# A change to a kernel

A Trainium2 kernel in Tile for eight cores. Each change is traced through the code before it is run; then its result is given, and at the end why.

## The inputs

From the reference program:

~~~python
kernel_name = 'mk_adj_resnorm_d2_adj_r2_90cfc2'
~~~

The reference program's inputs, by name, type and shape, before any split over the cores:

~~~text
x: bfloat16 [4096, 128]
adj: bfloat16 [4096, 4096]
L0_gnn_x2: bfloat16 [4096, 128]
L0_gnn_eps1: bfloat16 [1]
L0_gnn_eps2: bfloat16 [1]
L0_gnn_W1: bfloat16 [3, 128, 128]
L0_gnn_b1: bfloat16 [3, 128]
L0_gnn_W2: bfloat16 [3, 128, 128]
L0_gnn_b2: bfloat16 [3, 128]
L0_gnn_Wm: bfloat16 [128, 256]
L0_gnn_bm: bfloat16 [128]
L1_gnn_gcn_w: bfloat16 [128, 128]
L1_gnn_gcn_b: bfloat16 [128]
L1_gnn_ln_g: bfloat16 [128]
L1_gnn_ln_b: bfloat16 [128]
L1_gnn_w_in: bfloat16 [128, 512]
L1_gnn_conv_w: bfloat16 [256, 4]
L1_gnn_conv_b: bfloat16 [256]
L1_gnn_w_xp: bfloat16 [256, 40]
L1_gnn_w_dt: bfloat16 [8, 256]
L1_gnn_b_dt: bfloat16 [256]
L1_gnn_A_log: bfloat16 [256, 16]
L1_gnn_D_skip: bfloat16 [256]
L1_gnn_w_out: bfloat16 [256, 128]
~~~

## The kernel

This version passes the check below. Lines that stand in the diff are not repeated here, as marked.

~~~python
from contextlib import ExitStack
import concourse.bass as bass
from concourse import mybir
from concourse.masks import make_identity
BF = mybir.dt.bfloat16
F32 = mybir.dt.float32
AF = mybir.ActivationFunctionType
ALU = mybir.AluOpType
GROUP = [list(range(8))]
N = 4096
KB = 32
NS = 2
W = 259
OD, EV = 2, 131
EPS = 1e-5
def input_shard_spec():
    return {}
def kernel(tc, ins, outs):
    nc = tc.nc
    out = outs[0]
# ... lines 21 to 32 stand in the diff
        def mm(o, l, r, st=True, sp=True):
            nc.tensor.matmul(o, l, r, start=st, stop=sp)
# ... lines 35 to 41 stand in the diff
                nc.sync.dma_start(
# ... lines 43 to 59 stand in the diff
        ident = cst.tile([128, 128], BF, name="ident")
        make_identity(nc, ident[:])
        gd = nc.gpsimd.dma_start
        w_nat = cst.tile([128, 8, 128], BF, name="w_nat")
# ... lines 64 to 111 stand in the diff
        nc.vector.memset(epsc[:], EPS)
# ... lines 113 to 120 stand in the diff
        cas = [cst.tile([128, 514], BF, name=f"cas{i}") for i in range(4)]
        for c in cas:
            nc.vector.memset(c[:, 0:1], 0.0)
            nc.vector.memset(c[:, 513:514], 0.0)
        xs_dt = [cst.tile([128, 8, 128], BF, name=f"xsdt{j}") for j in range(NS)]
        for t in xs_dt:
# ... lines 127 to 146 stand in the diff
        rsel = cst.tile([128, 2, 4, 128], BF, name="rsel")
        a_sc = cst.tile([128, 4], F32, name="a_sc")
        lng = cst.tile([128, 2], F32, name="lng")
        dsk = cst.tile([128, 2], F32, name="dsk")
        cw = cst.tile([128, 2, 4], F32, name="cw")
        diag = cst.tile([128, 4, 2, 128], BF, name="diag")
        w_k = cst.tile([128, 4, 2, 128], BF, name="w_k")
# ... lines 154 to 203 stand in the diff
            for i, src in enumerate(srcs):
                st = wk.tile([128, 6], F32, name="st")
                nc.vector.bn_stats(st[:], src)
                nc.vector.bn_aggr(mv[:, i, :], st[:])
            lv = wk.tile([128, n, 1], F32, name="lv")
            nc.scalar.activation(lv[:], mv[:, :, 1:2], AF.Ln, bias=epsc[:])
            nc.scalar.activation(lv[:], lv[:], AF.Exp, scale=-0.5)
            for i in range(n):
                nc.vector.tensor_scalar(dsts[i], srcs[i], mv[:, i, 0:1], lv[:, i, :], ALU.subtract, ALU.mult)
        def l1_products(i, j):
# ... lines 214 to 257 stand in the diff
            pre = wk.tile([128, 128], F32, name="pre")
            nc.vector.tensor_tensor(pre[:], pl[:], xb[:, j, two, :], ALU.add)
            layer_norm([pre[:]], [x_new[:, j, two, :]])
            dst = x_all[:, j * 8:(j + 1) * 8, two, :]
            with tc.collective(replica_groups=GROUP, shared_outs=[dst], sems=1) as cc:
# ... lines 263 to 319 stand in the diff
            nc.vector.tensor_scalar(h[:], hn[:], lng[:, 0:1], lng[:, 1:2], ALU.mult, ALU.add)
# ... lines 321 to 326 stand in the diff
                for e in range(2):
                    mm(px[:, a, e, :], brow[:, OFF_CB + a * 128:OFF_CB + (a + 1) * 128], ones[:, 0:128], True, False)
# ... lines 329 to 445 stand in the diff
                (sem,) = cc.sems
# ... lines 447 to 452 stand in the diff
            po = ps.tile([128, 2, 128], F32, name="po", tag="c", bufs=2)
# ... lines 454 to 475 stand in the diff
~~~

## The check

Each version is built for the chip and then run in the instruction-level simulator with its race detector on. The run must end, and the outputs must be finite and agree with the reference within bounds. A version can fail by a data race, a semaphore race, a deadlock, NaN or inf, wrong values, a read of memory that it has not written, or a refusal by the build. The simulator fills memory that was never written with NaN and refuses most reads of bytes that still belong to an earlier tile. Tile gives a tile its slot at its first write; tiles of one tag take their slots in the order in which the code first writes them, while other ready work may be reordered; a deadlock over slots is found when the kernel is built.

## Change 1, to the kernel above

~~~diff
--- before.py
+++ after.py
@@ -21,12 +21,14 @@
     pid_s = nc.sync.partition_id()
     pid_v = nc.vector.partition_id()
     pid_g = nc.gpsimd.partition_id()
+    ET = mybir.EngineType
     with (
         tc.tile_pool(name="cst", bufs=1) as cst,
         tc.tile_pool(name="big", bufs=1) as big,
         tc.tile_pool(name="wk", bufs=2) as wk,
         tc.tile_pool(name="ps", bufs=1, space=bass.MemoryType.PSUM) as ps,
         ExitStack() as late,
+        tc.manual_schedule(engines={ET.PE, ET.Activation, ET.DVE, ET.Pool, ET.SP}),
     ):
         early = ExitStack()
         st1 = early.enter_context(tc.tile_pool(name="st1", bufs=1))
@@ -35,7 +37,7 @@
         nc.scalar.preload_act_table_set("natural_log_exp_and_others")
         adj = ins["adj"]
         adj_v = adj[:, :].rearrange("(b p two) k -> b two p k", p=128, two=2)
-        adj_n = [st1.tile([128, N], BF, name="adjn", bufs=3) for _ in range(2 * NS)]
+        adj_n = [st1.tile([128, N], BF, name="adjn", bufs=4) for _ in range(2 * NS)]
         def load_adj(i, pieces):
             w = N // pieces
             for c in range(pieces):
@@ -43,17 +45,21 @@
                     out=adj_n[i][:, c * w:(c + 1) * w],
                     in_=adj_v[bass.ds(pid_s + (i // 2) * 8, 1), i % 2, :, c * w:(c + 1) * w].rearrange("u p k -> (u p) k"),
                 )
+        xr = cst.tile([128, NS, 2, 128], BF, name="xr")
+        x2r = st1.tile([128, NS, 2, 128], BF, name="x2r")
+        for t, name in ((xr, "x"), (x2r, "L0_gnn_x2")):
+            for j in range(NS):
+                nc.sync.dma_start(
+                    out=t[:, j],
+                    in_=ins[name][:, :].rearrange("(b p two) f -> b p two f", p=128, two=2)[bass.ds(pid_s + j * 8, 1)].rearrange("u p two f -> (u p) two f"),
+                )
         xk = st1.tile([128, 16, 2, 128], BF, name="xk")
         x2k = st1.tile([128, 16, 2, 128], BF, name="x2k")
         halo = st1.tile([6, N], BF, name="halo")
-        xr = cst.tile([128, NS, 2, 128], BF, name="xr")
-        x_v = ins["x"][:, :].rearrange("(b p two) f -> p b two f", p=128, two=2)
         load_adj(0, 4)
-        nc.sync.dma_start(out=xk[:], in_=x_v)
-        nc.sync.dma_start(out=x2k[:], in_=ins["L0_gnn_x2"][:, :].rearrange("(b p two) f -> p b two f", p=128, two=2))
-        load_adj(1, 1)
-        load_adj(2, 1)
-        load_adj(3, 1)
+        load_adj(1, 2)
+        load_adj(2, 2)
+        load_adj(3, 2)
         wrap = nc.sync.snap((pid_s * 256 + (N - 3)) % N)
         nc.sync.dma_start(out=halo[0:3, :], in_=adj[bass.ds(wrap, 3), :])
         nc.sync.dma_start(out=halo[3:6, :], in_=adj[bass.ds(pid_s * 256 + 2045, 3), :])
@@ -64,48 +70,52 @@
         for t, name in enumerate(("L0_gnn_W1", "L0_gnn_W2")):
             gd(out=w_nat[:, 3 * t:3 * t + 3, :], in_=ins[name][:, :, :].rearrange("l o f -> o l f"))
         gd(out=w_nat[:, 6:8, :], in_=ins["L0_gnn_Wm"][:, :].rearrange("o (t f) -> o t f", t=2))
-        OFF_B1, OFF_B2, OFF_BM, OFF_GB, OFF_CB, OFF_DT = 0, 384, 768, 896, 1024, 1280
-        brow = cst.tile([128, 1536], BF, name="brow")
+        for t, src in ((xk, xr), (x2k, x2r)):
+            dst = t[:].rearrange("p (j r) two f -> p j r (two f)", j=NS)
+            with tc.collective(replica_groups=GROUP, shared_outs=[dst], sems=1) as cc:
+                (sem,) = cc.sems
+                inc = cc.remote_dma_broadcast_einops(
+                    dst, src[:].rearrange("p j two f -> p j (two f)"), remote_sem=sem, repeat="R p j f -> S p j R f")
+                cc.wait_inc(sem, inc, acquire=[dst])
+        bcol_b = cst.tile([128, 9], BF, name="bcol_b")
+        for t, name in enumerate(("L0_gnn_eps1", "L0_gnn_eps2")):
+            gd(out=bcol_b[:, 6 + t:7 + t], in_=ins[name][:].rearrange("(u o) -> u o", u=1).to_broadcast([128, 1]))
+        for t, name in enumerate(("L0_gnn_b1", "L0_gnn_b2")):
+            gd(out=bcol_b[:, 3 * t:3 * t + 3], in_=ins[name][:, :].rearrange("l o -> o l"))
+        bm_b = cst.tile([128, 128], BF, name="bm_b")
+        gd(out=bm_b[:], in_=ins["L0_gnn_bm"][:].rearrange("(u o) -> u o", u=1).to_broadcast([128, 128]))
+        gd(out=bcol_b[:, 8:9], in_=ins["L1_gnn_gcn_b"][:].rearrange("(p o) -> p o", o=1))
+        OFF_CB, OFF_DT = 0, 256
+        brow = cst.tile([128, 512], BF, name="brow")
         nc.vector.memset(brow[:], 0.0)
-        for o, n, name in ((OFF_B1, 384, "L0_gnn_b1"), (OFF_B2, 384, "L0_gnn_b2")):
-            gd(out=brow[0:1, o:o + n], in_=ins[name][:, :].rearrange("(u l) o -> u (l o)", u=1))
-        eps_b = cst.tile([128, 2], BF, name="eps_b")
-        for t, name in enumerate(("L0_gnn_eps1", "L0_gnn_eps2")):
-            gd(out=eps_b[:, t:t + 1], in_=ins[name][:].rearrange("(u o) -> u o", u=1).to_broadcast([128, 1]))
-        for j in range(NS):
-            nc.sync.dma_start(
-                out=xr[:, j, :, :],
-                in_=ins["x"][:, :].rearrange("(b p two) f -> b p two f", p=128, two=2)[bass.ds(pid_s + j * 8, 1)].rearrange("u p two f -> (u p) two f"),
-            )
-        for o, n, name in ((OFF_BM, 128, "L0_gnn_bm"), (OFF_GB, 128, "L1_gnn_gcn_b"), (OFF_CB, 256, "L1_gnn_conv_b"), (OFF_DT, 256, "L1_gnn_b_dt")):
-            gd(out=brow[0:1, o:o + n], in_=ins[name][:].rearrange("(u o) -> u o", u=1))
-        gcn_w = cst.tile([128, 128], BF, name="gcn_w")
-        gd(out=gcn_w[:], in_=ins["L1_gnn_gcn_w"][:, :])
-        lng_b = cst.tile([128, 2], BF, name="lng_b")
-        for t, name in enumerate(("L1_gnn_ln_g", "L1_gnn_ln_b")):
-            gd(out=lng_b[:, t:t + 1], in_=ins[name][:].rearrange("(p o) -> p o", o=1))
+        w_xp = cst.tile([128, 2, 40], BF, name="w_xp")
+        gd(out=w_xp[:], in_=ins["L1_gnn_w_xp"][:, :].rearrange("(a p) k -> p a k", p=128))
         w_in = cst.tile([128, 512], BF, name="w_in")
         gd(out=w_in[:], in_=ins["L1_gnn_w_in"][:, :])
+        def late_weights():
+            gd(out=cw_b[:], in_=ins["L1_gnn_conv_w"][:, :].rearrange("(a p) k -> p a k", p=128))
+            gd(out=w_dt[:], in_=ins["L1_gnn_w_dt"][:, :])
+            alog_v = ins["L1_gnn_A_log"][:, :].rearrange("(a c h d) n -> c (d n) a h", a=2, c=8, h=2)
+            for a in range(2):
+                gd(out=alog_b[:, 2 * a:2 * a + 2], in_=alog_v[bass.ds(pid_g, 1), :, a, :].rearrange("u p h -> (u p) h"))
+            for o, name in ((OFF_CB, "L1_gnn_conv_b"), (OFF_DT, "L1_gnn_b_dt")):
+                gd(out=brow[0:1, o:o + 256], in_=ins[name][:].rearrange("(u o) -> u o", u=1))
+            gd(out=gcn_w[:], in_=ins["L1_gnn_gcn_w"][:, :])
+            for t, name in enumerate(("L1_gnn_ln_g", "L1_gnn_ln_b")):
+                gd(out=lng_b[:, t:t + 1], in_=ins[name][:].rearrange("(p o) -> p o", o=1))
+            gd(out=dsk_b[:], in_=ins["L1_gnn_D_skip"][:].rearrange("(a p) -> p a", p=128))
+            gd(out=w_out[:], in_=ins["L1_gnn_w_out"][:, :].rearrange("(a p) o -> p a o", p=128))
         cw_b = cst.tile([128, 2, 4], BF, name="cw_b")
-        gd(out=cw_b[:], in_=ins["L1_gnn_conv_w"][:, :].rearrange("(a p) k -> p a k", p=128))
-        w_xp = cst.tile([128, 2, 40], BF, name="w_xp")
-        gd(out=w_xp[:], in_=ins["L1_gnn_w_xp"][:, :].rearrange("(a p) k -> p a k", p=128))
         w_dt = cst.tile([8, 256], BF, name="w_dt")
-        gd(out=w_dt[:], in_=ins["L1_gnn_w_dt"][:, :])
+        alog_b = cst.tile([128, 4], BF, name="alog_b")
+        gcn_w = cst.tile([128, 128], BF, name="gcn_w")
+        lng_b = cst.tile([128, 2], BF, name="lng_b")
         dsk_b = cst.tile([128, 2], BF, name="dsk_b")
-        gd(out=dsk_b[:], in_=ins["L1_gnn_D_skip"][:].rearrange("(a p) -> p a", p=128))
         w_out = cst.tile([128, 2, 128], BF, name="w_out")
-        gd(out=w_out[:], in_=ins["L1_gnn_w_out"][:, :].rearrange("(a p) o -> p a o", p=128))
-        alog_b = cst.tile([128, 4], BF, name="alog_b")
-        alog_v = ins["L1_gnn_A_log"][:, :].rearrange("(a c h d) n -> c (d n) a h", a=2, c=8, h=2)
-        for a in range(2):
-            gd(out=alog_b[:, 2 * a:2 * a + 2], in_=alog_v[bass.ds(pid_g, 1), :, a, :].rearrange("u p h -> (u p) h"))
-        ones = cst.tile([128, W], BF, name="ones")
+        ones = cst.tile([128, 256], BF, name="ones")
         nc.vector.memset(ones[:], 1.0)
         mean_m = cst.tile([128, 128], BF, name="mean_m")
         nc.vector.memset(mean_m[:], 1.0 / 128)
-        cen_m = cst.tile([128, 128], BF, name="cen_m")
-        nc.vector.tensor_tensor(cen_m[:], ident[:], mean_m[:], ALU.subtract)
         eighth = cst.tile([128, 128], BF, name="eighth")
         nc.vector.memset(eighth[:], 0.125)
         epsc = cst.tile([128, 1], F32, name="epsc")
@@ -113,8 +123,6 @@
         hmask = cst.tile([128, 8], F32, name="hmask")
         nc.vector.memset(hmask[:], 1.0)
         nc.vector.memset(hmask[:, 0:1], 0.0)
-        hm = cst.tile([128, 1], F32, name="hm")
-        nc.vector.tensor_copy(hm[:], hmask[:, bass.ds(pid_v, 1)])
         states = [cst.tile([128, 2 + NS * 1024], BF, name=f"state{q}") for q in range(4)]
         for q in range(4):
             nc.vector.memset(states[q][:, 0:2], 0.0)
@@ -127,20 +135,23 @@
             nc.vector.memset(t[64:128].rearrange("p r m -> p (r m)"), 0.0)
         xs_du = [cst.tile([32, 8, 256], BF, name=f"xsdu{j}") for j in range(NS)]
         bcs = [cst.tile([128, 4, 8, 128], BF, name=f"bcs{j}") for j in range(NS)]
+        hm = cst.tile([128, 1], F32, name="hm")
+        cen_m = cst.tile([128, 128], BF, name="cen_m")
         w_t = cst.tile([128, 8, 128], BF, name="w_t")
-        twoeps = cst.tile([128, 2], F32, name="twoeps")
-        xb = cst.tile([128, NS, 2, 128], F32, name="xb")
+        bcol = cst.tile([128, 9], F32, name="bcol")
+        xb = cst.tile([128, NS, 2, 128], BF, name="xb")
         def setup_l0():
-            nc.vector.tensor_scalar(twoeps[:], eps_b[:], 2.0, None, ALU.add)
+            nc.vector.tensor_copy(hm[:], hmask[:, bass.ds(pid_v, 1)])
+            nc.vector.tensor_tensor(cen_m[:], ident[:], mean_m[:], ALU.subtract)
             pt = ps.tile([128, 8, 128], BF, name="pt", tag="c", bufs=2)
             for i in range(8):
                 nc.tensor.transpose(pt[:, i, :], w_nat[:, i, :], ident[:])
             nc.scalar.copy(w_t[:], pt[:])
+        def setup_cols():
+            nc.vector.tensor_copy(bcol[:], bcol_b[:])
+            nc.vector.tensor_scalar(bcol[:, 6:8], bcol[:, 6:8], 2.0, None, ALU.add)
         def setup_res():
-            bm_ps = ps.tile([128, 128], F32, name="bm_ps", tag="c", bufs=2)
-            mm(bm_ps[:], ones[:, 0:128], brow[:, OFF_BM:OFF_BM + 128])
-            for j in range(NS):
-                nc.vector.tensor_tensor(xb[:, j], xr[:, j], bm_ps[:].unsqueeze(1).to_broadcast([128, 2, 128]), ALU.add)
+            nc.vector.tensor_tensor(xb[:], xr[:], bm_b[:].unsqueeze(1).unsqueeze(1).to_broadcast([128, NS, 2, 128]), ALU.add)
         e0 = cst.tile([128, 4, 128], BF, name="e0")
         e1 = cst.tile([128, 4, 128], BF, name="e1")
         es = cst.tile([128, 4, 128], BF, name="es")
@@ -154,50 +165,55 @@
         xdt_t = cst.tile([8, 2, 128], BF, name="xdt_t")
         w_c = cst.tile([128, 2, 256], BF, name="w_c")
         w_bc = cst.tile([128, 2, 2, 128], BF, name="w_bc")
-        def setup_l1():
-            nc.vector.tensor_copy(lng[:], lng_b[:])
-            nc.vector.tensor_copy(dsk[:], dsk_b[:])
-            nc.vector.tensor_copy(cw[:], cw_b[:])
-            for k in range(4):
-                for a in range(2):
-                    nc.vector.tensor_scalar(diag[:, k, a, :], ident[:], cw[:, a, k:k + 1], None, ALU.mult)
-            for k in range(4):
-                pk = ps.tile([128, 2, 128], F32, name="pk", tag="c", bufs=2)
-                for a in range(2):
-                    mm(pk[:, a, :], ones[:, 0:128], diag[:, k, a, :])
-                nc.vector.tensor_tensor(w_k[:, k, :, :], pk[:], w_in[:, 0:256].rearrange("p (a c) -> p a c", a=2), ALU.mult)
-            pt = ps.tile([8, 2, 128], BF, name="pt8", tag="c", bufs=2)
-            for a in range(2):
-                nc.tensor.transpose(pt[:, a, :], w_xp[:, a, 0:8], ident[:])
-            nc.vector.tensor_copy(xdt_t[:], pt[:])
-            pk = ps.tile([128, 2, 256], F32, name="pk2", tag="c", bufs=2)
-            for a in range(2):
-                mm(pk[:, a, :], xdt_t[:, a, :], w_dt[:])
-            nc.vector.tensor_copy(w_c[:], pk[:])
+        def setup_bc():
             for t in range(2):
                 for a in range(2):
                     nc.gpsimd.tensor_copy(
                         w_bc[:, a, t, :].rearrange("p (d n) -> p d n", n=16),
                         w_xp[:, a, 8 + 16 * t:24 + 16 * t].unsqueeze(1).to_broadcast([128, 8, 16]),
                     )
-        def setup_scan():
-            nc.scalar.activation(a_sc[:], alog_b[:], AF.Exp)
-            nc.vector.tensor_scalar(a_sc[:], a_sc[:], -1.0, None, ALU.mult)
+        def setup_sel():
             for t, e in ((0, e0), (1, e1)):
                 nc.gpsimd.tensor_copy(
                     e[:].rearrange("p (a h) (d n) -> p a (h d) n", a=2, n=16),
                     ident[:, 0:64].rearrange("p (a e c) -> p e a c", a=2, e=2)[:, t].unsqueeze(3).to_broadcast([128, 2, 16, 16]),
                 )
             nc.gpsimd.tensor_add(es[:], e0[:], e1[:])
-            for t, e in ((0, e0), (1, e1)):
-                pt = ps.tile([128, 4, 128], BF, name="pt", tag="c", bufs=2)
-                for q in range(4):
-                    nc.tensor.transpose(pt[:, q, :], e[:, q, :], ident[:])
-                nc.vector.tensor_copy(rsel[:, t, :, :], pt[:])
+        def setup_diag():
+            nc.vector.tensor_copy(cw[:], cw_b[:])
+            for k in range(4):
+                for a in range(2):
+                    nc.vector.tensor_scalar(diag[:, k, a, :], ident[:], cw[:, a, k:k + 1], None, ALU.mult)
+        def setup_wk(k):
+            pk = ps.tile([128, 2, 128], F32, name="pk", tag="c", bufs=2)
+            for a in range(2):
+                mm(pk[:, a, :], ones[:, 0:128], diag[:, k, a, :])
+            nc.vector.tensor_tensor(w_k[:, k, :, :], pk[:], w_in[:, 0:256].rearrange("p (a c) -> p a c", a=2), ALU.mult)
+        def setup_wc1():
+            pt = ps.tile([8, 2, 128], BF, name="pt8", tag="c", bufs=2)
+            for a in range(2):
+                nc.tensor.transpose(pt[:, a, :], w_xp[:, a, 0:8], ident[:])
+            nc.vector.tensor_copy(xdt_t[:], pt[:])
+        def setup_wc2():
+            pk = ps.tile([128, 2, 256], F32, name="pk2", tag="c", bufs=2)
+            for a in range(2):
+                mm(pk[:, a, :], xdt_t[:, a, :], w_dt[:])
+            nc.scalar.copy(w_c[:], pk[:])
+        def setup_rsel(t):
+            pt = ps.tile([128, 4, 128], BF, name="pt", tag="c", bufs=2)
+            for q in range(4):
+                nc.tensor.transpose(pt[:, q, :], (e0, e1)[t][:, q, :], ident[:])
+            nc.scalar.copy(rsel[:, t, :, :], pt[:])
+        def setup_a():
+            nc.scalar.activation(a_sc[:], alog_b[:], AF.Exp)
+            nc.vector.tensor_scalar(a_sc[:], a_sc[:], -1.0, None, ALU.mult)
+            nc.vector.tensor_copy(lng[:], lng_b[:])
+            nc.vector.tensor_copy(dsk[:], dsk_b[:])
         adj_t = big.tile([128, KB, NS * W], BF, name="adj_t")
         x_new = cst.tile([128, NS, 2, 128], BF, name="x_new")
         x_all = big.tile([128, 16, 2, 128], BF, name="x_all")
         g_ps = [ps.tile([128, W], F32, name=f"g{j}", tag=f"g{j}") for j in range(NS)]
+        ax = ps.tile([128, 2, 4, 128], F32, name="ax", tag="ax")
         def layer_norm(srcs, dsts):
             n = len(srcs)
             mv = wk.tile([128, n, 2], F32, name="mv")
@@ -214,44 +230,42 @@
             for r in range(8):
                 b, two = (i // 2) * 8 + r, i % 2
                 mm(g_ps[j][:], x_all[:, b, two, :], adj_t[:, 2 * b + two, j * W:(j + 1) * W], i == 0 and r == 0, i == 3 and r == 7)
-        def l0_tile(i):
-            j, two = i // 2, i % 2
-            c0 = j * W + (EV, OD)[two]
-            for b in range(4):
-                pt = ps.tile([128, 8, 128], BF, name="pt", tag="t", bufs=2)
-                for k in range(8):
-                    kb = b * 8 + k
-                    src = adj_n[i][:, (kb // 2) * 256:(kb // 2 + 1) * 256].rearrange("p (m two) -> p two m", two=2)[:, kb % 2, :]
-                    nc.tensor.transpose(pt[:, k, :], src, ident[:])
-                dst = adj_t[:, b * 8:(b + 1) * 8, c0:c0 + 128]
-                if b % 2:
-                    nc.scalar.copy(dst, pt[:])
-                else:
-                    nc.vector.tensor_copy(dst, pt[:])
-            ax = ps.tile([128, 2, 512], F32, name="ax", tag="ax")
-            for t, xx in enumerate((xk, x2k)):
-                for kb in range(KB):
-                    mm(ax[:, t, 0:128], xx[:, kb // 2, kb % 2, :], adj_t[:, kb, c0:c0 + 128], kb == 0, kb == KB - 1)
-            return ax
-        def l0_chain(i, ax):
+        def tcol(i):
+            return (i // 2) * W + (EV, OD)[i % 2]
+        def tr(i, b):
+            pt = ps.tile([128, 8, 128], BF, name="pt", tag="t", bufs=2)
+            for k in range(8):
+                kb = b * 8 + k
+                src = adj_n[i][:, (kb // 2) * 256:(kb // 2 + 1) * 256].rearrange("p (m two) -> p two m", two=2)[:, kb % 2, :]
+                nc.tensor.transpose(pt[:, k, :], src, ident[:])
+            dst = adj_t[:, b * 8:(b + 1) * 8, tcol(i):tcol(i) + 128]
+            if b % 2:
+                nc.scalar.copy(dst, pt[:])
+            else:
+                nc.vector.tensor_copy(dst, pt[:])
+        def prod(i, g):
+            t = g // 4
+            for kb in range((g % 4) * 8, (g % 4) * 8 + 8):
+                mm(ax[:, i % 2, t, :], (xk, x2k)[t][:, kb // 2, kb % 2, :], adj_t[:, kb, tcol(i):tcol(i) + 128], kb == 0, kb == KB - 1)
+        def l0_chain(i):
             j, two = i // 2, i % 2
             hs = []
             for t in range(2):
                 h = wk.tile([128, 128], BF, name=f"h{t}", bufs=3)
-                nc.vector.tensor_scalar(h[:], ax[:, t, 0:128], twoeps[:, t:t + 1], None, ALU.mult)
+                nc.vector.tensor_scalar(h[:], ax[:, i % 2, t, :], bcol[:, 6 + t:7 + t], None, ALU.mult)
                 hs.append(h)
+            yield
             for l in range(3):
                 for t in range(2):
                     pl = ps.tile([128, 128], F32, name="pl", tag="c", bufs=2)
-                    o = (OFF_B1, OFF_B2)[t] + l * 128
-                    mm(pl[:], brow[:, o:o + 128], ones[:, 0:128], True, False)
-                    mm(pl[:], w_t[:, 3 * t + l, :], hs[t][:], False, True)
+                    mm(pl[:], w_t[:, 3 * t + l, :], hs[t][:])
                     h = wk.tile([128, 128], BF, name=f"h{t}", bufs=3)
                     if t == 0:
-                        nc.scalar.activation(h[:], pl[:], AF.Relu)
+                        nc.scalar.activation(h[:], pl[:], AF.Relu, bias=bcol[:, 3 * t + l:3 * t + l + 1])
                     else:
-                        nc.vector.tensor_scalar(h[:], pl[:], 0.0, None, ALU.max)
+                        nc.vector.tensor_scalar(h[:], pl[:], bcol[:, 3 * t + l:3 * t + l + 1], 0.0, ALU.add, ALU.max)
                     hs[t] = h
+                yield
             pl = ps.tile([128, 128], F32, name="pl", tag="c", bufs=2)
             for t in range(2):
                 mm(pl[:], hs[t][:], w_t[:, 6 + t, :], t == 0, t == 1)
@@ -263,57 +277,100 @@
                 (sem,) = cc.sems
                 inc = cc.remote_dma_broadcast_einops(dst, x_new[:, j, two, :], remote_sem=sem, repeat="R p f -> S p R f")
                 cc.wait_inc(sem, inc, acquire=[dst])
-        ax = l0_tile(0)
+            yield
+        def halo_cols():
+            pt = ps.tile([128, KB, 6], BF, name="pth", tag="t", bufs=2)
+            for kb in range(KB):
+                src = halo[:, (kb // 2) * 256:(kb // 2 + 1) * 256].rearrange("p (m two) -> p two m", two=2)[:, kb % 2, :]
+                nc.tensor.transpose(pt[:, kb, :], src, ident[0:6, 0:6])
+            for j in range(NS):
+                nc.vector.tensor_copy(adj_t[:, :, j * W:j * W + 1], pt[:, :, 3 * j:3 * j + 1])
+                nc.vector.tensor_copy(adj_t[:, :, j * W + 1:j * W + 2], pt[:, :, 3 * j + 2:3 * j + 3])
+                nc.vector.tensor_copy(adj_t[:, :, j * W + EV - 1:j * W + EV], pt[:, :, 3 * j + 1:3 * j + 2])
+        for b in range(4):
+            tr(0, b)
         setup_l0()
-        setup_res()
-        l0_chain(0, ax)
-        ax = l0_tile(1)
-        l0_chain(1, ax)
-        setup_l1()
-        ax = l0_tile(2)
-        l0_chain(2, ax)
-        setup_scan()
-        pt = ps.tile([128, KB, 6], BF, name="pth", tag="t", bufs=2)
-        for kb in range(KB):
-            src = halo[:, (kb // 2) * 256:(kb // 2 + 1) * 256].rearrange("p (m two) -> p two m", two=2)[:, kb % 2, :]
-            nc.tensor.transpose(pt[:, kb, :], src, ident[0:6, 0:6])
-        for j in range(NS):
-            nc.vector.tensor_copy(adj_t[:, :, j * W:j * W + 1], pt[:, :, 3 * j:3 * j + 1])
-            nc.vector.tensor_copy(adj_t[:, :, j * W + 1:j * W + 2], pt[:, :, 3 * j + 2:3 * j + 3])
-            nc.vector.tensor_copy(adj_t[:, :, j * W + EV - 1:j * W + EV], pt[:, :, 3 * j + 1:3 * j + 2])
-        ax = l0_tile(3)
-        l0_chain(3, ax)
+        tr(1, 0)
+        tr(1, 1)
+        for g in range(4):
+            prod(0, g)
+        tr(1, 2)
+        prod(0, 4)
+        prod(0, 5)
+        tr(1, 3)
+        prod(0, 6)
+        prod(0, 7)
+        setup_cols()
+        late_weights()
+        fill = {
+            1: {2: setup_res, 7: setup_bc},
+            2: {0: setup_diag, 5: lambda: setup_wk(0), 6: lambda: setup_wk(1), 7: setup_sel},
+            3: {0: lambda: setup_wk(2), 1: lambda: setup_wk(3), 5: setup_wc1, 6: setup_wc2},
+        }
+        for i in range(1, 4):
+            ch = l0_chain(i - 1)
+            next(ch)
+            for g in range(8):
+                if g % 2 == 0 and i < 3:
+                    tr(i + 1, g // 2)
+                if g == 2 and i == 3:
+                    halo_cols()
+                prod(i, g)
+                if g in (1, 2, 3, 5):
+                    next(ch)
+                if g in fill[i]:
+                    fill[i][g]()
+        ch = l0_chain(3)
+        next(ch)
+        l1_products(0, 0)
+        next(ch)
+        l1_products(0, 1)
+        next(ch)
+        l1_products(1, 0)
+        next(ch)
+        l1_products(1, 1)
+        next(ch)
+        setup_a()
+        setup_rsel(0)
+        setup_rsel(1)
+        l1_products(2, 0)
+        l1_products(2, 1)
+        l1_products(3, 0)
         early.close()
         sc = late.enter_context(tc.tile_pool(name="sc", bufs=2, reuse_waits="tile"))
-        for i in range(4):
-            l1_products(i, 0)
-            l1_products(i, 1)
         zg = cst.tile([128, NS, 2, 2, 128], BF, name="zg")
         skip = cst.tile([128, NS, 2, 2, 128], BF, name="skip")
         def silu(pz, dst):
             ev = wk.tile([128, 2, 256], F32, name="ev")
             nc.vector.tensor_scalar(ev[:], pz[:], -40.0, None, ALU.max)
+            yield
             nc.scalar.activation(ev[:], ev[:], AF.Exp, scale=-1.0)
             nc.scalar.activation(ev[:], ev[:], AF.Ln, bias=1.0)
+            yield
             nc.scalar.activation(ev[:], ev[:], AF.Exp, scale=-1.0)
+            yield
             nc.vector.tensor_tensor(dst, pz[:], ev[:], ALU.mult)
+        kept = {}
         def chain(j):
             gt = wk.tile([128, W], BF, name="gt")
             nc.scalar.copy(gt[:], g_ps[j][:])
+            yield
             ph = ps.tile([128, W], F32, name="ph", tag="c", bufs=2)
-            mm(ph[:], brow[:, OFF_GB:OFF_GB + 128], ones[:], True, False)
-            mm(ph[:], gcn_w[:], gt[:], False, True)
+            mm(ph[:], gcn_w[:], gt[:])
             hr = wk.tile([128, W], BF, name="hr")
-            nc.scalar.activation(hr[:], ph[:], AF.Relu)
+            nc.scalar.activation(hr[:], ph[:], AF.Relu, bias=bcol[:, 8:9])
+            yield
             pc = ps.tile([128, W], F32, name="pc", tag="c", bufs=2)
             mm(pc[:], cen_m[:], hr[:])
             sq = wk.tile([128, W], BF, name="sq")
             nc.scalar.activation(sq[:], pc[:], AF.Square)
+            yield
             pv = ps.tile([128, W], F32, name="pv", tag="c", bufs=2)
             mm(pv[:], mean_m[:], sq[:])
             rs = wk.tile([128, W], F32, name="rsw")
             nc.scalar.activation(rs[:], pv[:], AF.Ln, bias=epsc[:])
             nc.scalar.activation(rs[:], rs[:], AF.Exp, scale=-0.5)
+            yield
             hn = wk.tile([128, W], BF, name="hn")
             nc.vector.tensor_tensor(hn[:], pc[:], rs[:], ALU.mult)
             h = wk.tile([128, W], BF, name="hln")
@@ -321,6 +378,7 @@
             if j == 0:
                 nc.vector.tensor_scalar(h[:, 0:2], h[:, 0:2], hm[:], None, ALU.mult)
                 nc.vector.tensor_scalar(h[:, EV - 1:EV], h[:, EV - 1:EV], hm[:], None, ALU.mult)
+            yield
             taps = ((OD - 2, EV - 1, OD - 1, EV), (EV - 1, OD - 1, EV, OD))
             px = ps.tile([128, 2, 2, 128], F32, name="px", tag="c", bufs=2)
             for a in range(2):
@@ -329,117 +387,134 @@
                     for k in range(4):
                         mm(px[:, a, e, :], w_k[:, k, a, :], h[:, taps[e][k]:taps[e][k] + 128], False, k == 3)
             u = wk.tile([128, 2, 2, 128], BF, name="u")
-            silu(px[:].rearrange("p a e m -> p a (e m)"), u[:].rearrange("p a e m -> p a (e m)"))
+            yield from silu(px[:].rearrange("p a e m -> p a (e m)"), u[:].rearrange("p a e m -> p a (e m)"))
+            yield
             pd = ps.tile([128, 2, 256], F32, name="pd", tag="c", bufs=2)
             uf = u[:].rearrange("p a e m -> p a (e m)")
             for o in range(2):
                 mm(pd[:, o, :], brow[:, OFF_DT + o * 128:OFF_DT + (o + 1) * 128], ones[:, 0:256], True, False)
                 for a in range(2):
                     mm(pd[:, o, :], w_c[:, a, o * 128:(o + 1) * 128], uf[:, a, :], False, a == 1)
+            av = wk.tile([128, 2, 256], F32, name="av")
+            nc.scalar.activation(av[:], pd[:], AF.Abs)
             pbc = ps.tile([128, 2, 256], F32, name="pbc", tag="c", bufs=2)
             for t in range(2):
                 for a in range(2):
                     mm(pbc[:, t, :], w_bc[:, a, t, :], uf[:, a, :], a == 0, a == 1)
+            yield
             bcb = wk.tile([128, 4, 128], BF, name="bcb")
             nc.vector.tensor_copy(bcb[:], pbc[:].rearrange("p t (e m) -> p (t e) m", e=2))
-            av = wk.tile([128, 2, 256], F32, name="av")
-            nc.scalar.activation(av[:], pd[:], AF.Abs)
             nc.scalar.activation(av[:], av[:], AF.Exp, scale=-1.0)
+            yield
             nc.scalar.activation(av[:], av[:], AF.Ln, bias=1.0)
+            yield
             sdt = wk.tile([128, 2, 2, 128], BF, name="sdt")
             nc.vector.scalar_tensor_tensor(sdt[:].rearrange("p a e m -> p a (e m)"), pd[:], 0.0, av[:], ALU.max, ALU.add)
             sdu = wk.tile([128, 2, 2, 128], BF, name="sdu")
             nc.vector.tensor_tensor(sdu[:], sdt[:], u[:], ALU.mult)
             dt_d, du_d, bc_d = xs_dt[j][0:64, :, :], xs_du[j][:], bcs[j][:]
-            with tc.collective(replica_groups=GROUP, shared_outs=[dt_d, du_d, bc_d], sems=1) as cc:
-                (sem,) = cc.sems
-                inc = cc.remote_dma_broadcast_einops(
-                    dt_d, sdt[:].rearrange("p a e m -> p (a e) m"), remote_sem=sem,
+            with tc.collective(replica_groups=GROUP, shared_outs=[dt_d, du_d, bc_d], sems=3) as cc:
+                inc_b = cc.remote_dma_broadcast_einops(bc_d, bcb[:], remote_sem=cc.sems[2], repeat="R p g m -> S p g R m")
+                inc_t = cc.remote_dma_broadcast_einops(
+                    dt_d, sdt[:].rearrange("p a e m -> p (a e) m"), remote_sem=cc.sems[0],
                     rearrange="R (S c) g m -> S (g c) R m", sizes=dict(S=8))
-                inc += cc.remote_dma_broadcast_einops(
-                    du_d, sdu[:].rearrange("p a e m -> p a (e m)"), remote_sem=sem,
+                inc_u = cc.remote_dma_broadcast_einops(
+                    du_d, sdu[:].rearrange("p a e m -> p a (e m)"), remote_sem=cc.sems[1],
                     rearrange="R (S c) a f -> S (a c) R f", sizes=dict(S=8))
-                inc += cc.remote_dma_broadcast_einops(bc_d, bcb[:], remote_sem=sem, repeat="R p g m -> S p g R m")
-                cc.wait_inc(sem, inc, acquire=[dt_d, du_d, bc_d])
+                cc.wait_inc(cc.sems[0], inc_t, acquire=[dt_d])
+                cc.wait_inc(cc.sems[1], inc_u, acquire=[du_d])
+                cc.wait_inc(cc.sems[2], inc_b, acquire=[bc_d])
+            kept[j] = (h, u, bcb, sdu)
+            yield
+        def gate(j):
+            h, u, bcb, sdu = kept[j]
+            pr = wk.tile([128, 128], BF, name="pr")
+            nc.gpsimd.tensor_tensor(pr[:], bcb[:, 0, :], bcb[:, 2, :], ALU.mult)
+            yield
+            pcb = ps.tile([128, 128], F32, name="pcb", tag="c", bufs=2)
+            mm(pcb[:], eighth[:], pr[:])
             pz = ps.tile([128, 2, 2, 128], F32, name="pz", tag="c", bufs=2)
             for a in range(2):
                 for e in range(2):
                     c0 = (EV, OD)[e]
                     mm(pz[:, a, e, :], w_in[:, 256 + a * 128:384 + a * 128], h[:, c0:c0 + 128])
-            silu(pz[:].rearrange("p a e m -> p a (e m)"), zg[:, j].rearrange("p a e m -> p a (e m)"))
-            pr = wk.tile([128, 128], BF, name="pr")
-            nc.gpsimd.tensor_tensor(pr[:], bcb[:, 0, :], bcb[:, 2, :], ALU.mult)
-            pcb = ps.tile([128, 128], F32, name="pcb", tag="c", bufs=2)
-            mm(pcb[:], eighth[:], pr[:])
-            for a in range(2):
-                nc.gpsimd.tensor_scalar(skip[:, j, a], u[:, a], dsk[:, a:a + 1], 0.0, ALU.mult, ALU.add)
+            yield
             tcb = wk.tile([128, 2, 128], BF, name="tcb")
             nc.vector.tensor_tensor(tcb[:], sdu[:, :, 0, :], pcb[:].unsqueeze(1).to_broadcast([128, 2, 128]), ALU.mult)
-            nc.gpsimd.tensor_tensor(skip[:, j, :, 0, :], skip[:, j, :, 0, :], tcb[:], ALU.add)
-        def scan_in(j, hf, q):
+            for a in range(2):
+                nc.vector.scalar_tensor_tensor(skip[:, j, a, 0, :], u[:, a, 0, :], dsk[:, a:a + 1], tcb[:, a, :], ALU.mult, ALU.add)
+                nc.scalar.mul(skip[:, j, a, 1, :], u[:, a, 1, :], dsk[:, a:a + 1])
+            yield
+            yield from silu(pz[:].rearrange("p a e m -> p a (e m)"), zg[:, j].rearrange("p a e m -> p a (e m)"))
+            yield
+        steps = [(j, hf, q) for j in range(NS) for hf in range(2) for q in range(4)]
+        NST = len(steps)
+        live = {}
+        def s_dma(s):
+            j, hf, q = steps[s]
             r0 = 4 * hf
-            xf = xs_dt[j][:, r0:r0 + 4, :].rearrange("p r m -> p (r m)")
             ur = sc.tile([128, 4, 2, 128], BF, name="ur", bufs=4)
             nc.sync.dma_start(
                 out=ur[:].rearrange("p r e m -> p (r e m)"),
                 in_=xs_du[j][8 * q:8 * q + 8, r0:r0 + 4, :].rearrange("p r f -> p (r f)").unsqueeze(1).to_broadcast([8, 16, 1024]))
+            live[s] = dict(ur=ur)
+        def s_exp(s):
+            j, hf, q = steps[s]
+            d = live[s]
+            xf = xs_dt[j][:, 4 * hf:4 * hf + 4, :].rearrange("p r m -> p (r m)")
             pa = ps.tile([128, 2, 512], F32, name="pa", tag="ax")
             mm(pa[:, 0, :], e0[:, q, :], xf)
             mm(pa[:, 1, :], e1[:, q, :], xf)
             psm = ps.tile([128, 512], F32, name="psm", tag="g0")
             mm(psm[:], es[:, q, :], xf)
-            a01 = sc.tile([128, 2, 512], BF, name="a01")
-            nc.scalar.activation(a01[:], pa[:], AF.Exp, scale=a_sc[:, q:q + 1])
-            ap = sc.tile([128, 512], F32, name="ap")
-            nc.scalar.activation(ap[:], psm[:], AF.Exp, scale=a_sc[:, q:q + 1])
-            bb = sc.tile([128, 2, 512], BF, name="bb")
+            d["a01"] = sc.tile([128, 2, 512], BF, name="a01", bufs=3)
+            nc.scalar.activation(d["a01"][:], pa[:], AF.Exp, scale=a_sc[:, q:q + 1])
+            d["ap"] = sc.tile([128, 512], F32, name="ap", bufs=3)
+            nc.scalar.activation(d["ap"][:], psm[:], AF.Exp, scale=a_sc[:, q:q + 1])
+        def s_bb(s):
+            j, hf, q = steps[s]
+            d = live[s]
+            d["bb"] = sc.tile([128, 2, 512], BF, name="bb", bufs=3)
             nc.vector.tensor_tensor(
-                bb[:].rearrange("p e (r m) -> p e r m", r=4), ur[:].rearrange("p r e m -> p e r m"),
-                bcs[j][:, 0:2, r0:r0 + 4, :], ALU.mult)
-            w = sc.tile([128, 512], BF, name="w")
-            nc.gpsimd.tensor_tensor(w[:], bb[:, 0, :], a01[:, 1, :], ALU.mult)
-            ca = cas[q]
-            nc.gpsimd.tensor_tensor(ca[:, 1:513], bcs[j][:, 2, r0:r0 + 4, :].rearrange("p r m -> p (r m)"), a01[:, 0, :], ALU.mult)
-            return ap, bb, w, ca
-        def scan_out(j, hf, q, parts, yp):
-            ap, bb, w, ca = parts
-            pb = ps.tile([128, 512], F32, name="pb", tag="t", bufs=2)
-            mm(pb[:], ident[:], bb[:, 1, :], True, False)
-            mm(pb[:], ident[:], w[:], False, True)
+                d["bb"][:].rearrange("p e (r m) -> p e r m", r=4), d["ur"][:].rearrange("p r e m -> p e r m"),
+                bcs[j][:, 0:2, 4 * hf:4 * hf + 4, :], ALU.mult)
+        def s_pool(s):
+            j, hf, q = steps[s]
+            d = live[s]
+            d["w"] = sc.tile([128, 512], BF, name="w", bufs=3)
+            nc.gpsimd.tensor_tensor(d["w"][:], d["bb"][:, 0, :], d["a01"][:, 1, :], ALU.mult)
+            nc.gpsimd.tensor_tensor(
+                cas[q][:, 1:513], bcs[j][:, 2, 4 * hf:4 * hf + 4, :].rearrange("p r m -> p (r m)"), d["a01"][:, 0, :], ALU.mult)
+        def s_beta(s):
+            d = live[s]
+            d["pb"] = ps.tile([128, 512], F32, name="pb", tag="t", bufs=2)
+            mm(d["pb"][:], ident[:], d["bb"][:, 1, :], True, False)
+            mm(d["pb"][:], ident[:], d["w"][:], False, True)
+        def s_scan(s):
+            j, hf, q = steps[s]
+            d = live[s]
             st = states[q]
             o = (2 * j + hf) * 512
             init = 0.0 if o == 0 else st[:, o + 1:o + 2]
-            nc.vector.tensor_tensor_scan(st[:, o + 2:o + 514], ap[:], pb[:], init, ALU.mult, ALU.add)
-            y1 = sc.tile([128, 512], BF, name="y1")
+            nc.vector.tensor_tensor_scan(st[:, o + 2:o + 514], d["ap"][:], d["pb"][:], init, ALU.mult, ALU.add)
+            d["y1"] = sc.tile([128, 512], BF, name="y1")
             c1 = bcs[j][:, 3, 4 * hf:4 * hf + 4, :].rearrange("p r m -> p (r m)")
-            nc.vector.tensor_tensor(y1[:], c1, st[:, o + 2:o + 514], ALU.mult)
-            mm(yp[:], rsel[:, 1, q, :], y1[:], q == 0, False)
-            y0 = sc.tile([128, 514], BF, name="y0")
-            nc.vector.tensor_tensor(y0[:], ca[:], st[:, o:o + 514], ALU.mult)
-            mm(yp[:], rsel[:, 0, q, :], y0[:, 1:513], False, q == 3)
+            nc.vector.tensor_tensor(d["y1"][:], c1, st[:, o + 2:o + 514], ALU.mult)
+            d["y0"] = sc.tile([128, 514], BF, name="y0")
+            nc.vector.tensor_tensor(d["y0"][:], cas[q][:], st[:, o:o + 514], ALU.mult)
         ys = {}
-        yps = {}
-        def scan_steps():
-            steps = [(j, hf, q) for j in range(NS) for hf in range(2) for q in range(4)]
-            pend = []
-            for s in steps:
-                if s == (1, 0, 0):
-                    pass
-                pend.append((s, scan_in(*s)))
-                if len(pend) > 1:
-                    yield from out_step(pend.pop(0))
-            while pend:
-                yield from out_step(pend.pop(0))
-        def out_step(item):
-            (j, hf, q), parts = item
+        def s_out(s):
+            j, hf, q = steps[s]
+            d = live.pop(s)
             if q == 0:
-                yps[0] = ps.tile([128, 512], F32, name="yp", tag="g1")
-            scan_out(j, hf, q, parts, yps[0])
+                live["yp"] = ps.tile([128, 512], F32, name="yp", tag="g1")
+            yp = live["yp"]
+            mm(yp[:], rsel[:, 1, q, :], d["y1"][:], q == 0, False)
+            mm(yp[:], rsel[:, 0, q, :], d["y0"][:, 1:513], False, q == 3)
             if q == 3:
                 if hf == 0:
                     ys[j] = sc.tile([64, 8, 128], BF, name="ys")
-                nc.scalar.copy(ys[j][:, 4 * hf:4 * hf + 4, :].rearrange("p r m -> p (r m)"), yps[0][0:64, :])
-            yield (j, hf, q)
+                nc.scalar.copy(ys[j][:, 4 * hf:4 * hf + 4, :].rearrange("p r m -> p (r m)"), yp[0:64, :])
         def finish(j):
             yr = sc.tile([128, 4, 128], BF, name="yr")
             with tc.collective(replica_groups=GROUP, shared_outs=[yr[:]], sems=1) as cc:
@@ -447,6 +522,8 @@
                 inc = cc.remote_dma_broadcast_einops(
                     yr[:], ys[j][:], remote_sem=sem, rearrange="R (g c) S m -> S (R c) g m", sizes=dict(g=4))
                 cc.wait_inc(sem, inc, acquire=[yr[:]])
+            yield
+            yield
             yg = sc.tile([128, 2, 2, 128], BF, name="yg")
             nc.vector.tensor_tensor(yg[:], yr[:].rearrange("p (a e) m -> p a e m", e=2), skip[:, j], ALU.add)
             nc.vector.tensor_tensor(yg[:], yg[:], zg[:, j], ALU.mult)
@@ -454,22 +531,68 @@
             for e in range(2):
                 for a in range(2):
                     mm(po[:, e, :], yg[:, a, e, :], w_out[:, a, :], a == 0, a == 1)
+            yield
             pre = sc.tile([128, 2, 128], F32, name="pre2")
             nc.vector.tensor_tensor(pre[:], po[:], x_new[:, j], ALU.add)
             fo = sc.tile([128, 2, 128], BF, name="fo")
             layer_norm([pre[:, e, :] for e in range(2)], [fo[:, e, :] for e in range(2)])
+            yield
             fa = sc.tile([128, 8, 256], BF, name="fa")
             with tc.collective(replica_groups=GROUP, shared_outs=[fa[:]], sems=1) as cc:
                 (sem,) = cc.sems
                 inc = cc.remote_dma_broadcast_einops(fa[:], fo[:].rearrange("p e f -> p (e f)"), remote_sem=sem, repeat="R p f -> S p R f")
                 cc.wait_inc(sem, inc, acquire=[fa[:]])
-            nc.sync.dma_start(
+            nc.scalar.dma_start(
                 out=out[j * 2048:(j + 1) * 2048, :].rearrange("(r p two) f -> p r (two f)", p=128, two=2), in_=fa[:])
-        chain(0)
-        chained = finished = False
-        for j, hf, q in scan_steps():
-            if (j, hf, q) == (0, 0, 1):
-                chain(1)
-            if (j, hf, q) == (1, 0, 1):
-                finish(0)
-        finish(1)
+            yield
+        c0 = chain(0)
+        next(c0)
+        next(c0)
+        l1_products(3, 1)
+        for _ in c0:
+            pass
+        c1 = chain(1)
+        next(c1)
+        def bg_gen():
+            yield from c1
+            yield from gate(0)
+            yield from gate(1)
+        bg = bg_gen()
+        fin = iter(())
+        s_dma(0)
+        s_dma(1)
+        s_dma(2)
+        s_exp(0)
+        s_bb(0)
+        s_pool(0)
+        s_exp(1)
+        s_bb(1)
+        s_beta(0)
+        for s in range(NST):
+            if s + 3 < NST:
+                s_dma(s + 3)
+            s_scan(s)
+            if s + 2 < NST:
+                s_exp(s + 2)
+            next(bg, None)
+            if s + 1 < NST:
+                s_pool(s + 1)
+            next(bg, None)
+            if s + 1 < NST:
+                s_beta(s + 1)
+            if s + 2 < NST and not s + 2 in (8,):
+                s_bb(s + 2)
+            next(bg, None)
+            if s >= 8:
+                next(fin, None)
+            s_out(s)
+            if s == 7:
+                fin = finish(0)
+            if s + 2 == 8:
+                s_bb(8)
+        for _ in bg:
+            pass
+        for _ in fin:
+            pass
+        for _ in finish(1):
+            pass
~~~

### Trace

1. Hunks in order.
- `tc.manual_schedule` for five engines.
- `adjn` to 4 slots; `xr`, `x2r` loaded as this core's blocks; `xk`, `x2k` filled by two collectives (1 sem each).
- Biases move from `brow` to `bcol_b`/`bcol` and `bm_b`; `brow` shrinks to 512, `ones` to 256; late weights load in a function.
- `xb` becomes BF; setup is split into small functions.
- `ax` becomes one 2-bank PSUM tile; `l0_tile` splits into `tr`/`prod`; `l0_chain`, `silu`, `chain`, `gate`, `finish` become generators.
- The scan splits into eight stages; the exchange in `chain` takes 3 sems; the output DMA moves to the scalar queue.

2. Does the gathered `xk` match the old layout? Block b = pid + 8j goes to source `xr[:, j]`. The destination view is `p (j r) two f -> p j r (two f)`, with "R p j f -> S p j R f", so core r lands at j*8+r = b. The first consumer is `prod(0, 0)`, after `wait_inc(..., acquire=[dst])`. Both sources are loaded before the collectives are written, and neither destination had an earlier writer. The layout agrees.

3. Moved weights: who writes before the first read? `cw_b` … `w_out` are created after `late_weights` is defined but before it is called, after `prod(0, 7)`. Their readers come later: `setup_diag` (i=2, g=0), `setup_wc2` (i=3, g=6), `setup_a`, `chain`, `finish`. `brow` is memset over 512 columns; reads reach OFF_DT+256 = 512. `ones` is read to 256 at most. `bcol` columns are 0–2 b1, 3–5 b2, 6–7 eps+2, 8 gcn_b; the reads 3t+l, 6+t and 8:9 match, and `setup_cols` precedes the first `l0_chain`. `xb` is written at i=1, g=2 and read by the fifth `next(ch)` at g=5. `hm` and `cen_m` are written in `setup_l0`. Every byte has its writer first.

4. Are the generator trips enough? `l0_chain` yields once after `hs`, three times in the layer loop, and once after the collective: 5. The loop gives one plus g in (1,2,3,5): 5. The last chain gets five explicit calls, so `x_all` of i=3 is sent before `l1_products(3, 0)`. `tr(2)` runs in i=1 and `tr(3)` in i=2, both at g=0,2,4,6; `halo_cols` is in i=3, before any `l1_products`. All eight (i, j) products appear, with (3,1) after two calls of `c0`. The third call of `c0`, or `next(c1)`, is what could read too early: `g_ps[0]` is complete before `next(c0)`, and `g_ps[1]` is complete before `next(c1)`. No product is missing.

5. PSUM. Banks: g0, g1 = 2; `ax` 2×4×128×4 = 4 KiB = 2; "t" 2; "c" 2: 8. Does a start flag in `ax` destroy a neighbour? Tiles t=0 and t=1 share one bank; `prod` g=0..3 finishes all 32 matmuls of t=0 before g=4 starts t=1. The Trainium skill's PSUM page says that the first matmul's flag clears bits and not data, so the completed t=0 sum survives. Tile i uses bank i%2 while chain i-1 reads the other; reuse by i+1 is a write after a read written earlier in the same tile. That closes it.

6. Can a slot wait reach forward on an engine whose order is now fixed? Tag "c" has two slots. In `chain`: ph; pc with pv, where pc is last read by `hn` before px is written; px is consumed by `silu` before pd; pd and pbc are then read before the chain ends. In `gate`: pcb and pz. A third tile could come from `po` in `finish`. Count: `chain` yields 13, one already taken, leaving 12; two gates add 7 each, so 26. Three calls per step end them in s=8. `fin` gets its first call at s=8, its second at s=9, and writes `po` only at s=10. No third tile meets pcb and pz.

7. Scan slots. At step s, `s_exp(s+2)` needs `a01` and `ap` slots of s-1 (3 bufs), last read by `s_pool(s-1)` in step s-2 and `s_scan(s-1)`. `bb(s+2)` replaces bb(s-1), read by pool and beta earlier. `pb(s+1)` replaces pb(s-1), already scanned. `ur(s+3)` replaces ur(s-1). `cas[(s+1)%4]` was last read by `s_scan(s-3)`. First trip: exp(0), bb(0), pool(0), beta(0) precede scan(0). Last, s=15: no advance stages, scan and out only. `yp` on g1 first appears at `s_out(0)`, after `gt` of chain 1; at s=4 it waits for the scalar copy from s=3. Each wait looks backward in program order, so no cycle forms.

8. Does j=1 data arrive before use? The twelfth call of `bg` is the third in s=3, and runs chain 1's collective. `s_dma(8)` is at s=5, `s_exp(8)` at s=6; `s_bb(8)` is deferred to the end of s=6, before `s_pool(8)` at s=7. `finish(0)` first runs at s=8, after `s_out(7)` filled `ys[0]`; gate 0 ended in s=6 and filled `skip` and `zg`. Order holds.

9. Could the three semaphores let one transfer stand for another? `inc_t`, `inc_u`, `inc_b` go to sems 0, 1, 2, and each wait names its own sem, increment and destination. None is shared between two destinations.

10. Space. Bytes per partition, padding to 32: `cst` about 78,200; `big` 33,152+8,192 = 41,344; `wk` about 28,200; `st1` 32,768+16,384+8,192+1,024 = 58,368. The sum is about 206,100, against about 212,800 (the Trainium skill's SBUF page gives about 208 KiB usable). `sc` is about 53,300, less than the closed `st1`. It fits, by nearly 7 KiB.

11. Legality and values. `nc.gpsimd` touches no PSUM (`pr`, `w`, `cas`, `e`, `w_bc`, for instance, are in SBUF). The sums keep their meaning: skip = u*dsk, plus `tcb` for e=0; biases are added in fp32 after the matmul. `nc.scalar.mul` with a `[128,1]` operand fits the skill's per-partition scale; the helper's argument check is not printed. The output DMA on the scalar queue is plain, which is allowed there.

12. `early.close()` lies after the last reader of `adj_n`, `halo`, `xk`, `x2k` and `x2r`; `sc` waits per tile through `reuse_waits="tile"`. A peer's write into `yr` or `fa` goes through a collective on that destination; its handshake is inside the builder.

13. No step ended in a fault. The riskiest new access is the bounded "c" rotation beside `po` under fixed order; the 26-call count against `fin`'s start at s=8 closes it. The remaining risk is an unprinted builder check or a hang over collective waits. The forecast is a pass.

Verdict before the run: it passes the check (chance of passing: 77 in 100).

### Result

The version passed the check.

## Why change 1 passed

A near version read memory that it had not written, or went out of bounds:

~~~text
concourse.bass_interp.WorkerFailure: Worker process crashed during simulation: 1 (exit code 1), 2 (exit code 1), 3 (exit code 1), 4 (exit code 1), 5 (exit code 1), 6 (exit code 1), 7 (exit code 1)
Worker 1 raised RuntimeError: Attempt to read data for sbuf tensor adj_t_239 (id: 66) accessed memory that's partially uninitialized
(The other workers' errors are in this exception's `raised`, and on stderr.)
~~~

From that version to this one:

~~~diff
--- before.py
+++ after.py
@@ -279,4 +279,13 @@
                 cc.wait_inc(sem, inc, acquire=[dst])
             yield
+        def halo_cols():
+            pt = ps.tile([128, KB, 6], BF, name="pth", tag="t", bufs=2)
+            for kb in range(KB):
+                src = halo[:, (kb // 2) * 256:(kb // 2 + 1) * 256].rearrange("p (m two) -> p two m", two=2)[:, kb % 2, :]
+                nc.tensor.transpose(pt[:, kb, :], src, ident[0:6, 0:6])
+            for j in range(NS):
+                nc.vector.tensor_copy(adj_t[:, :, j * W:j * W + 1], pt[:, :, 3 * j:3 * j + 1])
+                nc.vector.tensor_copy(adj_t[:, :, j * W + 1:j * W + 2], pt[:, :, 3 * j + 2:3 * j + 3])
+                nc.vector.tensor_copy(adj_t[:, :, j * W + EV - 1:j * W + EV], pt[:, :, 3 * j + 1:3 * j + 2])
         for b in range(4):
             tr(0, b)
@@ -305,4 +314,6 @@
                 if g % 2 == 0 and i < 3:
                     tr(i + 1, g // 2)
+                if g == 2 and i == 3:
+                    halo_cols()
                 prod(i, g)
                 if g in (1, 2, 3, 5):
@@ -323,12 +334,4 @@
         setup_rsel(0)
         setup_rsel(1)
-        pt = ps.tile([128, KB, 6], BF, name="pth", tag="t", bufs=2)
-        for kb in range(KB):
-            src = halo[:, (kb // 2) * 256:(kb // 2 + 1) * 256].rearrange("p (m two) -> p two m", two=2)[:, kb % 2, :]
-            nc.tensor.transpose(pt[:, kb, :], src, ident[0:6, 0:6])
-        for j in range(NS):
-            nc.vector.tensor_copy(adj_t[:, :, j * W:j * W + 1], pt[:, :, 3 * j:3 * j + 1])
-            nc.vector.tensor_copy(adj_t[:, :, j * W + 1:j * W + 2], pt[:, :, 3 * j + 2:3 * j + 3])
-            nc.vector.tensor_copy(adj_t[:, :, j * W + EV - 1:j * W + EV], pt[:, :, 3 * j + 1:3 * j + 2])
         l1_products(2, 0)
         l1_products(2, 1)
@@ -572,4 +575,5 @@
             if s + 2 < NST:
                 s_exp(s + 2)
+            next(bg, None)
             if s + 1 < NST:
                 s_pool(s + 1)
~~~

The easiest place to break was the halo columns of `adj_t`. `l1_products` reads `adj_t[:, 2 * b + two, j * W:(j + 1) * W]`, all 259 columns of block j. `tr` writes only 128 columns from `tcol(i)`, starting at 131 or 2. Columns 0, 1 and 130 of each block come only from the three copies in `halo_cols`.

In this version `halo_cols()` runs at `g == 2 and i == 3`, inside the loop. The first `l1_products(0, 0)` is written after that loop, beside `l0_chain(3)`. All 259 columns therefore have a writer first: 2 to 129 and 131 to 258 from `tr`, and 0, 1, 130 from `halo_cols`.

The near version kept the copies after `setup_rsel(1)`, below the four products of i = 0 and 1. Those read the three columns unwritten, which fits the message "adj_t_239 ... partially uninitialized". The deciding rule is the checker's, shown by that message: a matmul's read of unwritten bytes, as here, is refused; and Tile by itself does not order a read behind a writer that the code places later.

The near version also lacked one `next(bg, None)` per step. Its run stopped earlier, so that difference was not tested by it. With two calls, `bg` would reach `c1`'s collective, its twelfth call, in s=5, after the `s_dma(8)` of that step.

On a chip. No chip run of this version is shown, and a pass in the simulator leaves that open.

The trace in hindsight. The forecast was right. Step 4 decided it: it places `halo_cols` in i=3 "before any `l1_products`", though without naming the columns, and step 13 ranked the "c" rotation as riskiest instead. Step 8's count of the twelfth `bg` call in s=3 holds and closes the second changed place.

Step 6's count holds too: `gate` yields 3 itself, 3 in `silu` and 1 last, 7 each, so 12+14 = 26 calls, three per step, and the 26th falls in s=8; step 8's "gate 0 ended in s=6" holds as well, since gate 0 ends on the 19th call. Step 1 is false in "eight stages": the scan splits into seven, `s_dma`, `s_exp`, `s_bb`, `s_pool`, `s_beta`, `s_scan` and `s_out`. Step 4 is wrong that the third call of `c0` could read a product too early: `chain(j)` reads `g_ps[j]` only on its first call. Step 11's "biases are added in fp32 after the matmul" holds for b1, b2 and the gcn bias only: the bm bias is folded into `xb`, which is BF, and the conv and dt biases still enter through a matmul with `ones`. None of these three changes the forecast.

The pass settles the doubts about `nc.scalar.mul` and the collective handshakes (steps 11, 12), which rested on unprinted builder code.

To carry over. When products are moved earlier to overlap a pipeline, check that every column of the slice they read has a writer placed above them, especially narrow edge columns filled by a separate routine. When a generator is advanced by counted calls, count the trip on which its collective is issued against the first consumer.
